# A change to a kernel

A Trainium2 kernel in raw Bass. Each change is traced through the code before it is run; then its result is given, and at the end why.

## The inputs

From the reference program:

~~~python
kernel_name = 'mk_adaln_attn_ffn_d1_seqx_r8_e2ea29'
~~~

The reference program's inputs, by name, type and shape:

~~~text
x: float32 [8, 128, 128]
fside_BxSxS_0: float32 [8, 128, 128]
itok_B_18_1004: int32 [8]
condB_tauraws: float32 [8]
cond_256: float32 [8, 32]
condB_bn2: float32 [8]
cond_1024: float32 [8, 128]
L0_cond_Wq: float32 [128, 128]
L0_cond_bq: float32 [128]
L0_cond_Wk: float32 [128, 128]
L0_cond_bk: float32 [128]
L0_cond_Wv: float32 [128, 128]
L0_cond_bv: float32 [128]
L0_cond_Wo: float32 [128, 128]
L0_cond_bo: float32 [128]
L0_cond_b_prev: float32 [1, 1, 128]
L0_cond_b_self: float32 [1, 1, 128]
L0_attn_wq: float32 [128, 128]
L0_attn_wkv: float32 [256, 128]
L0_attn_wo: float32 [128, 128]
L0_attn_gamma: float32 [128]
L0_attn_beta: float32 [128]
L0_cond2_tau_ctx: float32 []
L0_cond2_Wg: float32 [128, 256]
L0_cond2_bg: float32 [128]
L0_cond2_Wn1: float32 [32, 128]
L0_cond2_bn1: float32 [32]
L0_cond2_Wsoma: float32 [128, 128]
L0_cond2_bsoma: float32 [128]
L0_cond2_Wtemp: float32 [128, 128]
L0_cond2_btemp: float32 [128]
L0_cond2_Wout: float32 [128, 128]
L0_cond2_gamma: float32 [128]
L0_cond2_beta: float32 [128]
L0_ffn_W1: float32 [8, 128, 512]
L0_ffn_b1: float32 [8, 512]
L0_ffn_W2: float32 [8, 512, 128]
L0_ffn_b2: float32 [8, 128]
L0_ffn_Wr: float32 [128, 8]
L0_ffn_br: float32 [8]
~~~

## The kernel

This version passes the check below. Parts that the changes do not touch are left out, as marked.

~~~python
from contextlib import ExitStack
import concourse.bass as bass
from concourse import mybir
ALU = mybir.AluOpType
ACT = mybir.ActivationFunctionType
AX = mybir.AxisListType
F32 = mybir.dt.float32
BF16 = mybir.dt.bfloat16
I32 = mybir.dt.int32
U32 = mybir.dt.uint32
def fused_layer(nc, A, out):
    NB, T, D = A["x"].shape
    H = 16
    DH = D // H
    G = 4
    HALF = NB // 2
    HT = HALF * T
    NT = NB * T
# ... lines 19 to 28 left out
    with ctx:
        sb = lambda name, shape, dt=F32: ctx.enter_context(nc.sbuf_tensor("t_" + name, shape, dt))
        sem = lambda name: ctx.enter_context(nc.semaphore(name))
# ... lines 32 to 51 left out
        ecols = sb("ecols", [128, 8])
        EQ, EK, ES, EO, EWQ, EWK = range(6)
# ... lines 54 to 60 left out
        s2T = sb("s2T", [128, NT])
        qd = sb("qd", [128, NT])
        prodT = sb("prodT", [128, NT])
        Qv = sb("Qv", [128, G, NT])
        Ks = sb("Ks", [128, NT])
# ... lines 66 to 116 left out
        ctxT = s2T
        mod = sb("mod", [128, NB, ND])
        tempT = attnT
        somaT = qd
# ... lines 121 to 158 left out
        q_room = flat(Qv, "p g t -> p (g t)")
        w_room = flat(Qw, "p g t -> p (g t)")
        v_room = flat(v_pad, "p b h e -> p (b h e)")
        vw_room = flat(vw_pad, "p b h e -> p (b h e)")
        p_room = flat(P, "p n t -> p (n t)")
        cut3 = lambda room, at, n, m: room[:, at:at + n * m].rearrange("p (n m) -> p n m", n=n)
        NG = 4
        Gb = q_room[:, 0:NG * ND * D].rearrange("p (k d c) -> p k d c", k=NG, d=ND)
        gateT, h1T, oT = (v_room[:, i * NT:(i + 1) * NT] for i in range(3))
        h1T = h1T[0:NH1]
        o_raw = cut3(v_room, 3 * NT, NB, D)
        zs = cut3(p_room, 0, TILES, ROW)
        W1 = cut3(w_room, 0, NE, FF)
        W2 = W2_all[:]
        wgate = cut3(prodT[:], 0, NB, D)
        ys = cut3(vw_room, 0, TILES, D)
        hsT = cut3(vw_room, TILES * D, 2, FF)
        W1_tile = cut3(vw_room, TILES * D + 2 * FF, 2, FF)
        sel = cut3(Kw[:], 0, NB, T)
        xb = x_tok
        b_dram = dram("b_dram", (3, NE, D), BF16)
        z_dram = dram("z_dram", (TILES * 128, ROW))
        ps = [ctx.enter_context(nc.psum_tensor(f"ps{i}", [128, 512], F32)) for i in range(8)]
        NM = 3
        MAX_BANKS, SCORE_BANKS = ps[0:NM], ps[NM:2 * NM]
        ZS_CUTS = (0, 2, 7, TILES)
        zs_part = lambda i: sum(i >= c for c in ZS_CUTS[1:])
        UNITS = G * NB
        TICKS = UNITS // 2
        PD = 2
        GROUPS = (range(0, HALF), range(HALF, NB - 1), range(NB - 1, NB))
        LAG_SCORES, LAG_VALUES = 3, 4
        batch_at = lambda t, lag: (t - lag) // 2 if (t - lag) % 2 == 0 and 0 <= t - lag < TICKS else None
        evac_batch = lambda t: batch_at(t, LAG_VALUES + 1)
        norm_batch = lambda t: batch_at(t, LAG_VALUES + 2)
        HAND = (TICKS, TICKS + LAG_VALUES)
        WINDOW_AT = TICKS + 2
        window_batch = lambda t, lag: t - WINDOW_AT - lag if 0 <= t - WINDOW_AT - lag < NB else None
        TURNS = WINDOW_AT + NB + 2
# ... lines 198 to 207 stand in the diff
                order += [(f"pvtr_{b}", 6 + b % 2), (f"attnT_{b}", 6 + b % 2)]
            b = batch_at(t, LAG_VALUES)
            if b is not None:
                order += [(f"val_{b}", 6 + b % 2)]
            order += {7: [("vp_1", 6)], 9: [("ss_1", 7)], 11: [("wT", 6)], 13: [("bo", 7)], 15: [("wF", 6)]}.get(t, [])
            if t == HAND[0]:
                order += [("bw", 2), ("hq_0", 0), ("hk_0", 1), ("hv_0", 2)]
            if t == WINDOW_AT + 1:
                order += [("wO", 6)]
            if t == HAND[1]:
                order += [("hq_1", 6), ("hk_1", 7), ("hv_1", 6)]
            order += {HAND[1] + 2: [("wC1", 7)], HAND[1] + 3: [("wC2", 6)], HAND[1] + 4: [("wR", 7)],
                      FRONT_AT: [("x1T_0", 6)], FRONT_AT + 1: [("ctxT_0", 7), ("gate_0", 6)],
                      FRONT_AT + 2: [("h1_0", 7)]}.get(t, [])
            w = window_batch(t, 1)
            if w is not None:
                order += [(f"wval_{w}", 4 + w % 2)]
            w = window_batch(t, 2)
            if w is not None:
                order += [(f"y_{w}", 4 + w % 2)]
        later = ["mod_0", "x1T_1", "ctxT_1", "h1_1", "mod_1", "gate_1",
                 "tg_0", "o_0", "tg_1", "o_1", "tg_2", "oT_0", "o_2", "oT_1", "lg_0", "lg_1", "rank"]
        order += [(name, 6 + n % 2) for n, name in enumerate(later)]
        order += [("soma_0", 4), ("soma_1", 5)]
        job = {}
        served = [0] * 8
        for name, bank in order:
            job[name] = (bank, served[bank])
            served[bank] += 1
        bank_full = [sem(f"bank_full{i}") for i in range(8)]
        bank_read = [sem(f"bank_read{i}") for i in range(8)]
        bank_of = lambda name: ps[job[name][0]]
        def job_wait_free(eng, name):
            bank, n = job[name]
            if n:
                eng.wait_ge(bank_read[bank], n)
        def job_full(ins, name):
            ins.then_inc(bank_full[job[name][0]], 1)
# ... lines 246 to 249 left out
        def job_wait_read(eng, name):
            eng.wait_ge(bank_read[job[name][0]], job[name][1] + 1)
        ld_len, ld_wq, ld_wk, ld_wv = sem("ld_len"), sem("ld_wq"), sem("ld_wk"), sem("ld_wv")
        ld_s2 = [sem("ld_s2_0"), sem("ld_s2_1")]
# ... lines 254 to 258 left out
        consts_ready, mask_ready, pos_ready = sem("consts_ready"), sem("mask_ready"), sem("pos_ready")
# ... lines 260 to 263 left out
        qv_vector, qv_pool = sem("qv_vector"), sem("qv_pool")
# ... lines 265 to 268 left out
        dve_step, pool_step = sem("dve_step"), sem("pool_step")
# ... lines 270 to 299 left out
        piece = lambda buf, p: buf[..., PIECES[p][0] * T:(PIECES[p][-1] + 1) * T]
# ... lines 301 to 361 left out
        def _(pool):
# ... lines 363 to 368 left out
            pool.affine_select(ident[:], ident[:], pattern=[[1, 128]], compare_op=ALU.is_equal, fill=0.0,
                               base=0, channel_multiplier=-1).then_inc(consts_ready, 1)
# ... lines 371 to 379 left out
            def select_tokens(p):
                pool.wait_ge(valid_ready, 1)
                pool.wait_ge(consts_ready, 1)
# ... lines 383 to 385 left out
            def queries(p, gs):
                job_wait_read(pool, f"q_{p}")
                pool.wait_ge(colmask_ready, 1)
                for g in gs:
                    m = pool.tensor_scalar(piece(Qv[:, g, :], p), piece(qd, p), colmask[:, g:g + 1], None, ALU.mult)
                m.then_inc(qv_pool, 1)
# ... lines 392 to 400 left out
            queries(0, range(G - 1, G))
            zero_values(0)
            queries(1, range(G - 1, G))
            pool.wait_ge(consts_ready, 1)
            pool.tensor_copy(identb[:], ident[:]).then_inc(consts_ready, 1)
            count_values(0)
            select_tokens(2)
            queries(2, range(G - 2, G))
# ... lines 409 to 418 left out
            def between(b):
# ... lines 420 to 450 left out
                if b == 4:
                    pool.wait_ge(ld_g1, 32)
                    job_wait_full(pool, "trX_1")
# ... lines 454 to 482 left out
            def window_queries(half):
                job_wait_read(pool, f"hq_{half}")
                pool.tensor_scalar(cut(Qw[:, G - 1, :], half), cut(qd, half), colmask[:, G - 1:G], None,
# ... lines 486 to 492 left out
            job_wait_full(pool, "trS2_1")
# ... lines 494 to 520 left out
            job_wait_read(pool, "soma_1")
            cs = tokens_of(GROUPS[2])
            pool.tensor_tensor(gateT[:, cs], gateT[:, cs], somaT[:, cs], ALU.mult).then_inc(gated_soma_ready, 1)
            inverse_std(1, GROUPS[1])
            inverse_std(1, GROUPS[2])
            norm_z(0)
            norm_z(1)
            pool.wait_ge(slot_ready, 1)
            pool.wait_ge(gate_ready, 1)
            pool.wait_ge(z_ready, 2)
            pool.wait_ge(token_no, 1)
            pool.wait_ge(z_zeroed, 16)
            for b in range(NB):
                pool.indirect_dma_start(out=z_dram, out_offset=bass.IndirectOffsetOnAxis(slot[:, b:b + 1], 0),
                                        in_=rows[:, b, :], in_offset=None).then_inc(z_out, 16)
            for i in range(TILES):
                pool.wait_ge(y_read, i + 1)
                pool.indirect_dma_start(
                    out=out.rearrange("b s c -> (b s) c"),
                    out_offset=bass.IndirectOffsetOnAxis(zs[:, i, TOKEN:TOKEN + 1].bitcast(U32), 0),
                    in_=ys[:, i, :], in_offset=None, bounds_check=NT - 1, oob_is_err=False).then_inc(y_out, 16)
            pool.wait_ge(y_out, 16 * TILES)
        @block.tensor
        def _(pe):
            def transposes(name, src, count):
                job_wait_free(pe, name)
                for i in range(count):
                    m = pe.transpose(bank_of(name)[:, i * 128:(i + 1) * 128], src(i), ident[:])
                job_full(m, name)
            def dense(name, lhsT, rhs, cols_):
                job_wait_free(pe, name)
                job_full(pe.matmul(bank_of(name)[:, 0:cols_], lhsT, rhs, start=True, stop=True), name)
            def four_batches(name, half, lhsT, rhs, n):
                job_wait_free(pe, name)
                for i in range(HALF):
                    b = half * HALF + i
                    m = pe.matmul(bank_of(name)[:, i * n:(i + 1) * n], lhsT(b), rhs(b), start=True, stop=True)
                job_full(m, name)
            tok = lambda src: lambda b: src[:, b * T:(b + 1) * T]
            always = lambda ap: lambda b: ap
            def bias_columns():
                pe.wait_ge(consts_ready, 1)
                pe.wait_ge(ld_rows, 16 * NROWS)
                job_wait_free(pe, "rowsT")
                job_full(pe.transpose(bank_of("rowsT")[:, 0:NROWS], bias_rows[:], ident[0:NROWS, 0:NROWS]), "rowsT")
            def some_batches(name, batches, lhsT, rhs):
                job_wait_free(pe, name)
                for i, b in enumerate(batches):
                    m = pe.matmul(bank_of(name)[:, i * T:(i + 1) * T], lhsT(b), rhs(b), start=True, stop=True)
                job_full(m, name)
            def transpose_self(p):
                pe.wait_ge(ld_s2[p // 2], 16)
                transposes(f"trS2_{p}", lambda i: s2_tok[:, PIECES[p][i], :], len(PIECES[p]))
            def transpose_keys(p):
                pe.wait_ge(sel_ready, p + 1)
                pe.wait_ge(ld_x[p // 2], 16)
                some_batches(f"trX_{p}", PIECES[p], lambda b: x_tok[:, b, :], lambda b: sel[:, b, :])
            def input_biases():
                pe.wait_ge(ld_wq, 16)
                pe.wait_ge(ld_wk, 16)
                job_wait_read(pe, "rowsT")
                job_wait_free(pe, "bcols")
                bank = bank_of("bcols")
                pe.matmul(bank[:, EQ:EQ + 1], wqkv[:, 0, :], cols[:, BSELF:BSELF + 1], start=True, stop=True)
                pe.matmul(bank[:, EK:EK + 1], wqkv[:, 1, :], cols[:, BPREV:BPREV + 1], start=True, stop=True)
                job_full(pe.matmul(bank[:, ES:ES + 1], wqkv[:, 1, :], cols[:, BSELF:BSELF + 1], start=True, stop=True), "bcols")
            def project_q(p):
                job_wait_read(pe, f"trS2_{p}")
                dense(f"q_{p}", wqkv[:, 0, :], piece(s2T, p), len(PIECES[p]) * T)
            def project_k(p):
                job_wait_read(pe, f"trX_{p}")
                dense(f"k_{p}", wqkv[:, 1, :], piece(xT, p), len(PIECES[p]) * T)
            def project_self_k(half):
                job_wait_read(pe, f"trS2_{half + 1}")
                dense(f"ks_{half}", wqkv[:, 1, :], cut(s2T, half), HT)
            def project_self_v(half):
                pe.wait_ge(ld_wv, 16)
                four_batches(f"vs_{half}", half, tok(s2T), always(wqkv[:, 2, :]), D)
            def project_v(half):
                job_wait_read(pe, f"trX_{half + 1}")
                four_batches(f"vp_{half}", half, tok(xT), always(wqkv[:, 2, :]), D)
            def self_scores(half):
                job_wait_read(pe, f"ks_{half}")
                four_batches(f"ss_{half}", half, tok(prodT), always(headsum[:]), H)
            def row_scores_free(t):
                b = 2 * t // G
                p = piece_of(b)
                if 2 * t == PIECES[p][0] * G:
                    pe.wait_ge(qv_vector, p + 1)
                    pe.wait_ge(qv_pool, p + 1)
                    job_wait_read(pe, f"k_{p}")
                if t == 0:
                    for name in ("bcols", "q_0"):
                        job_wait_read(pe, name)
                if 2 * t + 1 >= NM:
# ... lines 616 to 625 stand in the diff
                b, s = u // G, strip(u % G)
                m = pe.matmul(MAX_BANKS[u % NM][:, g * T:(g + 1) * T], Qv[s, g, b * T:(b + 1) * T],
                              Ks[s, b * T:(b + 1) * T], start=True, stop=True)
                if g == G - 1:
                    m.then_inc(max_full, 1)
            def score(u, g):
                b, s = u // G, strip(u % G)
                pe.matmul(SCORE_BANKS[u % NM][:, g * T:(g + 1) * T], Ks[s, b * T:(b + 1) * T],
                          Qv[s, g, b * T:(b + 1) * T], start=(g == 0), stop=False)
            def both_scores(t):
                first, second = t < TICKS, 0 <= t - LAG_SCORES < TICKS
                if first:
                    row_scores_free(t)
                if second:
                    scores_free(t - LAG_SCORES)
                for g in range(G):
                    for i in range(2):
                        if first:
                            row_score(2 * t + i, g)
                        if second:
                            score(2 * (t - LAG_SCORES) + i, g)
            def scores_shifted(t):
                if t == 0:
                    pe.wait_ge(consts_ready, 2)
                pe.wait_ge(negm_ready, t + 1)
                for u in (2 * t, 2 * t + 1):
                    b, j = u // G, u % G
                    for g in range(G):
                        h = G * j + g
                        m = pe.matmul(SCORE_BANKS[u % NM][:, g * T:(g + 1) * T], negm[:, b, h:h + 1].broadcast_to([128, 128]),
                                      identb[:], start=False, stop=(g == G - 1))
                    m.then_inc(scores_full, 1)
            def values(t):
                b = 2 * t // G
                pe.wait_ge(scores_read, 2 * t + 2)
                if t % 2 == 0:
                    job_wait_free(pe, f"val_{b}")
                    if b % HALF == 0:
# ... lines 664 to 687 left out
            def window_biases():
# ... lines 689 to 692 left out
                added = ecols[:, EO:EO + 1]
# ... lines 694 to 773 left out
                transposes(f"x1T_{half}", lambda i: x1[:, half * HALF + i, :], HALF)
            def context(half):
                if half == 0:
                    pe.wait_ge(ema_ready, 1)
                by_batch(f"ctxT_{half}", half, [lambda b: x1[:, b, :]], [ema[:, 0, :]], T)
            def hidden(half):
                if half == 0:
                    job_wait_read(pe, "wC1")
                    job_wait_read(pe, "wC2")
                job_wait_read(pe, f"x1T_{half}")
                name = f"h1_{half}"
                job_wait_free(pe, name)
                job_full(pe.matmul(bank_of(name)[0:NH1, :], wn1T[:], cut(x1T, half), start=True, stop=True), name)
            def input_gate(half):
                if half == 0:
                    job_wait_read(pe, "wC1")
                job_wait_read(pe, f"ctxT_{half}")
                by_batch(f"gate_{half}", half, [tok(x1T), tok(ctxT)], [wC[:, 0, :], wC[:, 1, :]], D)
            def modulation(half):
                job_wait_read(pe, f"h1_{half}")
                by_batch(f"mod_{half}", half, [tok(h1T)], [wn2T[:]], ND)
            def soma(half):
                job_wait_read(pe, f"y_{NB - 2 + half}")
                dense(f"soma_{half}", wC[:, 2, :], cut(x1T, half), HT)
            def traces(b):
                pe.wait_ge(blend_vector, b + 1)
                pe.wait_ge(blend_pool, b + 1)
                if b == 0:
                    pe.wait_ge(window_read, UNITS)
                group = [b in batches for batches in GROUPS].index(True)
                i = b - GROUPS[group][0]
                for d in range(ND):
                    m = pe.matmul(ps[group][:, i * T:(i + 1) * T], Gb[:, b % NG, d, :],
                                  ema[:, 1 + d, :], start=(d == 0), stop=(d == ND - 1))
                m.then_inc(blend_used, 1)
            def gate_of(group):
                pe.wait_ge(traces_read, group + 1)
                cs = tokens_of(GROUPS[group])
                dense(f"tg_{group}", wC[:, 3, :], tempT[:, cs], cs.stop - cs.start)
# ... lines 813 to 828 stand in the diff
                if b is not None:
# ... lines 830 to 843 stand in the diff
                if t == 4:
                    project_self_k(1)
                if t == 5:
                    project_self_v(1)
                if 0 <= t - LAG_SCORES < TICKS:
                    scores_shifted(t - LAG_SCORES)
                if 0 <= t - LAG_VALUES < TICKS:
                    values(t - LAG_VALUES)
                if t == 7:
                    project_v(1)
                if t == 9:
                    self_scores(1)
                if t == 11:
                    weights_transposed()
                if t == 13:
                    output_biases()
                if t == 15:
                    weights_product()
                if b is not None:
                    pe.wait_ge(attn_ready, b + 1)
                    transposes(f"attnT_{b}", lambda k: attn[:, b % 2, :], 1)
                w = window_batch(t, 0)
                if w is not None:
                    window_scores(w)
                if t == HAND[0]:
                    window_biases()
                    project_window(0)
                    project_window_v(0)
                if t == WINDOW_AT + 1:
                    weights_window_out()
                if t == HAND[1]:
                    project_window(1)
                    project_window_v(1)
                if t == HAND[1] + 2:
                    trace_weights()
                if t == HAND[1] + 3:
                    small_weights()
                if t == HAND[1] + 4:
                    router_job()
# ... lines 883 to 968 left out
                              start=True, stop=False)
                    for c in range(FC):
                        m = pe.matmul(o, hsT[:, n % 2, c * 128:(c + 1) * 128],
                                      W2[:, bass.ds(e, 1), c, :].rearrange("p a f -> p (a f)"), start=False,
                                      stop=(c == FC - 1))
                    m.then_inc(y_full, 1)
        @block.scalar
        def _(act):
            col = lambda a: a.rearrange("(p o) -> p o", o=1)
            act.dma_start(len_i[:], A["itok_B_18_1004"].partition_broadcast(128)).then_inc(ld_len, 16)
            act.dma_start(wqkv[:, 0, :], A["L0_cond_Wq"]).then_inc(ld_wq, 16)
            flat_row = lambda a: a.rearrange("(o c) -> o c", o=1)
            for i, a in ((BQ, flat_row(A["L0_cond_bq"])), (BK, flat_row(A["L0_cond_bk"])),
                         (BPREV, A["L0_cond_b_prev"].rearrange("a b c -> (a b) c")),
                         (BSELF, A["L0_cond_b_self"].rearrange("a b c -> (a b) c"))):
                act.dma_start(bias_rows[i:i + 1, :], a).then_inc(ld_rows, 16)
            def evac(name, dst, bias=None, rows=128):
                add = {} if bias is None else {"bias": bias}
                job_wait_full(act, name)
                fn = ACT.Copy if bias is None else ACT.Identity
                job_read(act.activation(dst, bank_of(name)[0:rows, 0:dst.shape[-1]], fn, **add), name)
            def self_values(half):
                name = f"vs_{half}"
                job_wait_full(act, name)
                job_read(act.activation(v_self[:, batches_of(half), :].rearrange("p b (d h) -> p b h d", h=H),
                                        bank_of(name)[:, :].rearrange("p (b h d) -> p b h d", b=HALF, d=DH), ACT.Copy), name)
            def values_masked(half):
                name = f"vp_{half}"
                job_wait_full(act, name)
                act.wait_ge(vpad_zero, half + 1)
                for b in range(half * HALF, half * HALF + HALF):
                    src = bank_of(name)[:, (b % HALF) * D:(b % HALF + 1) * D].rearrange("p (h d) -> p h d", d=DH)
                    for odd in range(2):
                        m = act.activation(v_pad[:, b, odd:H:2, 16 * odd:16 * odd + DH], src[:, odd:H:2, :], ACT.Copy,
                                           scale=valid[:, b:b + 1])
                job_read(m, name)
            def queries(buf, half, g, done):
                m = act.activation(buf[:, g, half * HT:half * HT + HT], cut(qd, half), ACT.Copy, scale=colmask[:, g:g + 1])
# ... lines 1007 to 1018 stand in the diff
            def values_evac(b):
                if b >= 2:
                    job_wait_full(act, f"pvtr_{b - 2}")
                job_wait_full(act, f"val_{b}")
                job_read(act.copy(pv_sb[:, b % 2, :], bank_of(f"val_{b}")[:, 0:2 * T]), f"val_{b}")
            def window_weights(w):
                for j in range(G):
                    act.wait_ge(window_full, G * w + j + 1)
                    if w >= 2 and j == 0:
                        job_wait_full(act, f"wval_{w - 2}")
                    act.activation(P[:, (G * w + j) % NP, :], ps[j][:, :], ACT.Sigmoid, scale=SCALE).then_inc(window_read, 1)
            def window_projections(half):
                if half == 0:
                    job_wait_read(act, "bw")
                evac(f"hq_{half}", cut(qd, half), ecols[:, EWQ:EWQ + 1])
                evac(f"hk_{half}", cut(Kw, half), ecols[:, EWK:EWK + 1])
                job_wait_read(act, f"hq_{half}")
                queries(Qw, half, G - 2, qw_scalar)
            def gelu(name, buf, rows, bias, half):
                job_wait_full(act, name)
                job_read(act.activation(cut(buf, half), bank_of(name)[0:rows, :], ACT.Gelu,
                                        bias=cols[0:rows, bias:bias + 1]), name)
            def gate_sigmoid(half):
                bs = batches_of(half)
                job_wait_read(act, f"gate_{half}")
                act.activation(wgate[:, bs, :], wgate[:, bs, :], ACT.Sigmoid).then_inc(gate_sig, 1)
            def mod_sigmoid(half):
                bs = batches_of(half)
                job_wait_read(act, f"mod_{half}")
                act.activation(mod[:, bs, :], mod[:, bs, :], ACT.Sigmoid).then_inc(mod_sig, 1)
# ... lines 1049 to 1061 stand in the diff
                    evac("q_2", piece(qd, 2), ecols[:, EQ:EQ + 1])
                if t == 3:
                    evac("k_2", piece(Ks, 2), ecols[:, EK:EK + 1])
                if 0 <= t - LAG_SCORES < TICKS:
                    weights_of(2 * (t - LAG_SCORES))
                    weights_of(2 * (t - LAG_SCORES) + 1)
                if t == 5:
                    self_values(1)
                if t == 7:
                    values_masked(1)
                b = evac_batch(t)
                if b is not None:
                    values_evac(b)
                if t == EMA_AT:
                    act.wait_ge(tau_ready, 1)
                    act.wait_ge(diff_ready, 1)
                d = t - EMA_AT
                if 0 <= d <= ND:
                    m = act.activation(ema[:, d, :], diff[:], ACT.Exp, scale=tau2[:, d:d + 1])
                    if d == ND:
                        m.then_inc(ema_exp, 1)
                if t == EMA_AT + 4:
                    act.wait_ge(blend_sub, 1)
                    act.activation(blend[:], blend[:], ACT.Exp).then_inc(blend_exp, 1)
                if t >= 2 and t % 2 == 0 and t // 2 - 1 < NB:
                    b = t // 2 - 1
                    act.wait_ge(sshift_ready, b + 1)
                    if b == 0:
                        act.wait_ge(valid_ready, 2)
                    act.activation(w_self[:, b, :], sshift[:, b, :], ACT.Exp, scale=self_scale[:, b:b + 1]).then_inc(wself_ready, 1)
                b = norm_batch(t)
                if b is not None:
                    job_wait_full(act, f"attnT_{b}")
                    job_read(act.copy(attnT[:, b * T:(b + 1) * T], bank_of(f"attnT_{b}")[:, 0:T]), f"attnT_{b}")
                w = window_batch(t, 0)
                if w is not None:
                    window_weights(w)
                if t == HAND[0]:
                    window_projections(0)
                if t == HAND[1]:
                    window_projections(1)
                if t == FRONT_AT:
                    act.wait_ge(ld_c, 16 * 11)
                    evac("x1T_0", cut(x1T, 0))
                if t == FRONT_AT + 1:
                    evac("ctxT_0", cut(ctxT, 0))
# ... lines 1108 to 1110 left out
            evac("x1T_1", cut(x1T, 1))
            evac("ctxT_1", cut(ctxT, 1))
# ... lines 1113 to 1141 left out
            evac("oT_0", cut(oT, 0))
# ... lines 1143 to 1149 left out
            evac("oT_1", cut(oT, 1))
# ... lines 1151 to 1163 left out
        def _(dve):
            counts = {}
            def link(ins, s=dve_step):
                counts[id(s)] = counts.get(id(s), 0) + 1
                ins.then_inc(s, 1)
                dve.wait_ge(s, counts[id(s)])
            def link_job(ins, name):
                job_read(ins, name)
                job_wait_read(dve, name)
            def evac_transposes(name, dst):
                job_wait_full(dve, name)
                job_read(dve.tensor_copy(dst, bank_of(name)[:, 0:dst.shape[-1]]), name)
            dve.wait_ge(pos_ready, 2)
            dve.wait_ge(ld_len, 16)
            link(dve.tensor_copy(len_f[:], len_i[:]))
            link(dve.tensor_scalar(valid[:], len_f[:], pidx[:, 0:1], None, ALU.is_gt), valid_ready)
            def select_token_0(p):
                for b in PIECES[p]:
                    m = dve.scalar_tensor_tensor(sel[0:1, b, :], pos_row[:], len_f[0:1, b:b + 1], sel[0:1, b, :],
                                                 ALU.is_ge, ALU.add)
                m.then_inc(sel_ready, 1)
            def queries(buf, of, name, gs, done):
                job_wait_read(dve, name)
                for g in gs:
                    m = dve.tensor_scalar(of(buf[:, g, :]), of(qd), colmask[:, g:g + 1], None, ALU.mult)
                m.then_inc(done, 1)
            dve.wait_ge(consts_ready, 1)
            for b in PIECES[0]:
                m = dve.tensor_scalar(sel[:, b, :], ident[:], valid[:, b:b + 1], None, ALU.mult)
            link(m)
            select_token_0(0)
            job_wait_full(dve, "rowsT")
            job_read(dve.tensor_copy(cols[:, 0:NROWS], bank_of("rowsT")[:, 0:NROWS]), "rowsT")
            dve.wait_ge(mask_ready, 1)
            dve.tensor_reduce(colmask[:], headsum[:].rearrange("p (j g) -> p g j", g=G), AX.X, ALU.add).then_inc(colmask_ready, 1)
            job_wait_read(dve, "rowsT")
            job_wait_full(dve, "bcols")
            dve.tensor_tensor(ecols[:, EQ:EK + 1], bank_of("bcols")[:, EQ:EK + 1], cols[:, BQ:BK + 1], ALU.add)
            job_read(dve.tensor_tensor(ecols[:, ES:ES + 1], bank_of("bcols")[:, ES:ES + 1], cols[:, BK:BK + 1], ALU.add), "bcols")
            evac_transposes("trX_0", piece(xT, 0))
# ... lines 1204 to 1213 stand in the diff
                job_wait_full(dve, name)
                job_wait_read(dve, f"q_{half + 1}")
                job_read(dve.scalar_tensor_tensor(cut(prodT, half), bank_of(name)[:, :], ecols[:, ES:ES + 1], cut(qd, half),
                                                  ALU.add, ALU.mult), name)
            def self_sums(half):
                name = f"ss_{half}"
                job_wait_full(dve, name)
                job_read(dve.tensor_scalar(nself[:, batches_of(half), :].rearrange("p b h -> p (b h)"),
                                           bank_of(name)[:, 0:HALF * H], -1.0, None, ALU.mult), name)
            def row_max(t):
                dve.wait_ge(max_full, 2 * t + 2)
                for u in (2 * t, 2 * t + 1):
                    b, j = u // G, u % G
                    dve.tensor_reduce(mx[:, b, G * j:G * j + G], MAX_BANKS[u % NM][:, :].rearrange("p (g t) -> p g t", g=G),
                                      AX.X, ALU.max).then_inc(max_read, 1)
            def shift(t):
                b = 2 * t // G
                hs = slice(2 * t % G * G, 2 * t % G * G + 2 * G)
                if b % HALF == 0:
                    job_wait_read(dve, f"ss_{half_of(b)}")
                dve.wait_ge(max_read, 2 * t + 2)
                dve.scalar_tensor_tensor(negm[:, b, hs], mx[:, b, hs], -1.0, nself[:, b, hs], ALU.mult, ALU.min).then_inc(negm_ready, 1)
                if t % 2 == 1:
                    dve.wait_ge(negm_ready, t + 1)
                    dve.tensor_tensor(sshift[:, b, :], negm[:, b, :], nself[:, b, :], ALU.subtract).then_inc(sshift_ready, 1)
            def normalise(b):
                name = f"pvtr_{b}"
                k = b % 2
                pvt = bank_of(name)[:, 0:H * 16].rearrange("p (h e) -> p e h", e=16)
                dh = lambda ap: ap.rearrange("p (d h) -> p d h", h=H)
                dve.wait_ge(wself_ready, b + 1)
                dve.wait_ge(wv_ready, b + 1)
                job_wait_full(dve, name)
                link(dve.tensor_tensor(den[:, k, :], pvt[:, DH, :], w_self[:, b, :], ALU.add))
                dve.reciprocal(rden[:, k, :], den[:, k, :]).then_inc(rden_ready, 1)
                link_job(dve.tensor_tensor(dh(wv[:, k, :]), pvt[:, 0:DH, :], dh(wv[:, k, :]), ALU.add), name)
                dve.wait_ge(rden_ready, b + 1)
                dve.tensor_tensor(dh(attn[:, k, :]), dh(wv[:, k, :]), bc_mid(rden[:, k, :], DH), ALU.mult).then_inc(attn_ready, 1)
# ... lines 1252 to 1264 left out
            def output_biases():
# ... lines 1266 to 1268 left out
                job_read(dve.tensor_tensor(ecols[:, EO:EO + 1], bank[:, D:D + 1], cols[:, BO:BO + 1], ALU.add), "bo")
# ... lines 1270 to 1272 left out
            def window_biases():
# ... lines 1274 to 1276 left out
                job_read(dve.tensor_copy(ecols[:, EWQ:EWK + 1], bank[:, D:D + 2]), "bw")
# ... lines 1278 to 1311 left out
                link(dve.scalar_tensor_tensor(x1[:, b, :], x1[:, b, :], mv[:, b, 0:1], gamma1[:], ALU.subtract, ALU.mult))
                dve.scalar_tensor_tensor(x1[:, b, :], x1[:, b, :], rstd[:, b:b + 1], xb[:, b, :], ALU.mult, ALU.add)\
                    .then_inc(x1_ready, 1)
            def gate_sums(half):
                name = f"gate_{half}"
                bs = batches_of(half)
                job_wait_full(dve, name)
                job_read(dve.tensor_tensor(wgate[:, bs, :], bank_of(name)[:, :].rearrange("p (b c) -> p b c", b=HALF),
                                           bc_mid(bg_bc[:], HALF), ALU.add), name)
            def mod_sums(half):
                bs = batches_of(half)
                name = f"mod_{half}"
                job_wait_full(dve, name)
                job_read(dve.tensor_tensor(mod[:, bs, :], bank_of(name)[:, 0:HALF * ND].rearrange("p (b c) -> p b c", b=HALF),
                                           bc_mid(bn2_bc[:], HALF), ALU.add), name)
            def gated_inputs(half):
                bs = batches_of(half)
                dve.wait_ge(gate_sig, half + 1)
                dve.tensor_tensor(wgate[:, bs, :], wgate[:, bs, :], x1[:, bs, :], ALU.mult).then_inc(gated_ready, 1)
            def modulate(half):
                bs = batches_of(half)
                dve.wait_ge(mod_sig, half + 1)
                dve.tensor_scalar(mod[:, bs, :], mod[:, bs, :], 0.5, None, ALU.add).then_inc(mod_ready, 1)
            def blended(b):
                if b % HALF == 0:
                    dve.wait_ge(gated_ready, half_of(b) + 1)
                    dve.wait_ge(mod_ready, half_of(b) + 1)
                if b >= NG:
                    dve.wait_ge(blend_used, b - NG + 1)
                for d in range(ND - PD):
                    m = dve.scalar_tensor_tensor(Gb[:, b % NG, d, :], wgate[:, b, :], mod[:, b, d:d + 1],
                                                 blend[:, d, :], ALU.mult, ALU.mult)
                m.then_inc(blend_vector, 1)
            def gated_soma(group):
                cs = tokens_of(GROUPS[group])
                job_wait_read(dve, f"tg_{group}")
                job_wait_read(dve, f"soma_{half_of(GROUPS[group][0])}")
                dve.tensor_tensor(gateT[:, cs], gateT[:, cs], somaT[:, cs], ALU.mult).then_inc(gated_soma_ready, 1)
            for t in range(TURNS):
# ... lines 1351 to 1356 stand in the diff
                    decays()
                    dve.wait_ge(sel_diag, 2)
# ... lines 1359 to 1366 stand in the diff
                if t == 4:
# ... lines 1368 to 1375 stand in the diff
                if t == 9:
                    self_sums(1)
                    shift(8)
                if t == 11:
                    weights_in()
                if t == 13:
                    output_biases()
                if t == 15:
                    weights_product()
                if 2 <= t < TICKS and t != 8:
                    shift(t)
                if t == HAND[0]:
                    window_biases()
                    queries(Qw, lambda a: cut(a, 0), "hq_0", range(G - 2), qw_vector)
                    window_v(0)
                if t == HAND[0] + 1:
                    dve.wait_ge(ld_c, 16 * 11)
                    dve.tensor_scalar(wr_g[:], wr[:], gb2[:, 0:1], None, ALU.mult).then_inc(wrg_ready, 1)
                    dve.wait_ge(blend_sum, 1)
                    dve.reciprocal(bl_small[:], bl_small[:]).then_inc(blend_inv, 1)
                if t == WINDOW_AT + 1:
                    job_wait_full(dve, "wO")
                    job_read(dve.tensor_copy(woT[:], bank_of("wO")[:, 0:D]), "wO")
                if t == HAND[1]:
                    queries(Qw, lambda a: cut(a, 1), "hq_1", range(G - 2), qw_vector)
                    window_v(1)
                if t == HAND[1] + 2:
                    job_wait_full(dve, "wC1")
                    job_read(dve.tensor_copy(wC[:, 0:4, :].rearrange("p g c -> p (g c)"), bank_of("wC1")[:, :]), "wC1")
                if t == HAND[1] + 3:
                    job_wait_full(dve, "wC2")
                    bank = bank_of("wC2")
                    dve.tensor_copy(wC[:, 4, :], bank[:, 0:128])
                    dve.tensor_copy(wn1T[:], bank[:, 128:128 + NH1])
                    dve.tensor_copy(wn2T[:], bank[0:NH1, 160:160 + ND])
                    job_read(dve.tensor_copy(b1T[:].rearrange("p e c -> p (e c)"), bank[:, 256:256 + NE * FC]), "wC2")
                if t == HAND[1] + 4:
                    job_wait_full(dve, "wR")
                    dve.tensor_tensor(br_bc[:], bank_of("wR")[:, NE:2 * NE], br_bc[:], ALU.add)
# ... lines 1415 to 1522 left out
~~~

## The check

Each version is built for the chip and then run in the instruction-level simulator with its race detector on. The run must end, and the outputs must be finite and agree with the reference within bounds. A version can fail by a data race, a semaphore race, a deadlock, NaN or inf, wrong values, a read of memory that it has not written, or a refusal by the build. The simulator fills memory that was never written with NaN and refuses most reads of bytes that still belong to an earlier tile.

## Change 1, to the kernel above

~~~diff
--- before.py
+++ after.py
@@ -198,10 +198,10 @@
         FRONT_AT = WINDOW_AT + HALF + 3
         PIECES = (range(0, 2), range(2, HALF), range(HALF, NB))
         piece_of = lambda b: [b in batches for batches in PIECES].index(True)
-        order = [("rowsT", 0), ("trS2_0", 6), ("bcols", 0), ("trS2_1", 6), ("q_0", 1), ("trX_0", 7), ("k_0", 3),
-                 ("q_1", 5), ("trX_1", 7), ("k_1", 4)]
-        order += [("ks_0", 5), ("trS2_2", 6), ("vs_0", 3), ("trX_2", 7), ("ss_0", 5), ("vp_0", 4), ("q_2", 6),
-                  ("k_2", 7), ("ks_1", 7), ("vs_1", 7)]
+        order = [("trS2_0", 6), ("rowsT", 0), ("trX_0", 7), ("bcols", 0), ("q_0", 1), ("k_0", 3), ("trS2_1", 6),
+                 ("trX_1", 7)]
+        order += [("q_1", 5), ("ks_0", 4), ("k_1", 3), ("vs_0", 5), ("trS2_2", 6), ("ss_0", 4), ("vp_0", 3),
+                  ("trX_2", 7), ("q_2", 6), ("k_2", 7), ("ks_1", 7), ("vs_1", 7)]
         for t in range(TURNS):
             b = norm_batch(t)
             if b is not None:
@@ -616,10 +616,10 @@
                     pe.wait_ge(max_read, 2 * t + 2 - NM)
             def scores_free(t):
                 if t == 0:
-                    for name in ("vs_0", "vp_0"):
+                    for name in ("vp_0", "ss_0"):
                         job_wait_read(pe, name)
                 if t == 1:
-                    job_wait_read(pe, "ss_0")
+                    job_wait_read(pe, "vs_0")
                 if 2 * t + 1 >= NM:
                     pe.wait_ge(scores_read, 2 * t + 2 - NM)
             def row_score(u, g):
@@ -813,16 +813,14 @@
             def output_of(group):
                 pe.wait_ge(gated_soma_ready, group + 1)
                 by_batch(f"o_{group}", None, [tok(gateT)], [wC[:, 4, :]], D, GROUPS[group])
+            transpose_self(0)
             bias_columns()
-            transpose_self(0)
+            transpose_keys(0)
             input_biases()
+            project_q(0)
+            project_k(0)
             transpose_self(1)
-            project_q(0)
-            transpose_keys(0)
-            project_k(0)
-            project_q(1)
             transpose_keys(1)
-            project_k(1)
             for t in range(TURNS):
                 both_scores(t)
                 b = norm_batch(t)
@@ -830,14 +828,16 @@
                     job_wait_read(pe, f"val_{b}")
                     transposes(f"pvtr_{b}", lambda k: pv_sb[:, b % 2, k * 128:(k + 1) * 128], 2)
                 if t == 0:
+                    project_q(1)
                     project_self_k(0)
+                if t == 1:
+                    project_k(1)
+                    project_self_v(0)
                     transpose_self(2)
-                if t == 1:
-                    project_self_v(0)
-                    transpose_keys(2)
                 if t == 2:
                     self_scores(0)
                     project_v(0)
+                    transpose_keys(2)
                     project_q(2)
                 if t == 3:
                     project_k(2)
@@ -1007,12 +1007,10 @@
                 if done is not None:
                     m.then_inc(done, 1)
             evac("trS2_0", piece(s2T, 0))
-            evac("trS2_1", piece(s2T, 1))
             job_wait_read(act, "bcols")
             evac("q_0", piece(qd, 0), ecols[:, EQ:EQ + 1])
             evac("k_0", piece(Ks, 0), ecols[:, EK:EK + 1])
-            evac("q_1", piece(qd, 1), ecols[:, EQ:EQ + 1])
-            evac("k_1", piece(Ks, 1), ecols[:, EK:EK + 1])
+            evac("trS2_1", piece(s2T, 1))
             def weights_of(u):
                 act.wait_ge(scores_full, u + 1)
                 act.activation(P[:, u % NP, :], SCORE_BANKS[u % NM][:, :], ACT.Exp, scale=SCALE).then_inc(scores_read, 1)
@@ -1049,13 +1047,15 @@
             EMA_AT = LAG_SCORES + 3
             for t in range(TURNS):
                 if t == 0:
-                    evac("trS2_2", piece(s2T, 2))
+                    evac("q_1", piece(qd, 1), ecols[:, EQ:EQ + 1])
                     act.wait_ge(tau_abs, 1)
                     act.activation(tau2[:], tau2[:], ACT.Exp, scale=-1.0).then_inc(tau_exp, 1)
                     act.wait_ge(tau_exp, 1)
                     act.activation(tau2[:], tau2[:], ACT.Ln, bias=1.0).then_inc(tau_exp, 1)
                 if t == 1:
+                    evac("k_1", piece(Ks, 1), ecols[:, EK:EK + 1])
                     self_values(0)
+                    evac("trS2_2", piece(s2T, 2))
                 if t == 2:
                     act.wait_ge(valid_ready, 1)
                     values_masked(0)
@@ -1204,10 +1204,9 @@
             dve.wait_ge(sel_diag, 1)
             select_token_0(1)
             dve.wait_ge(colmask_ready, 1)
+            job_wait_read(dve, "bcols")
             queries(Qv, lambda a: piece(a, 0), "q_0", range(G - 1), qv_vector)
             evac_transposes("trX_1", piece(xT, 1))
-            job_wait_read(dve, "bcols")
-            queries(Qv, lambda a: piece(a, 1), "q_1", range(G - 1), qv_vector)
             dve.tensor_scalar(self_scale[:], len_f[:], 0.5, SCALE, ALU.is_gt, ALU.mult).then_inc(valid_ready, 1)
             def self_products(half):
                 name = f"ks_{half}"
@@ -1351,6 +1350,8 @@
                 b = norm_batch(t)
                 if b is not None:
                     normalise(b)
+                if t == 5:
+                    self_products(1)
                 if t < TICKS:
                     row_max(t)
                 if t == 0:
@@ -1359,8 +1360,9 @@
                     select_token_0(2)
                 if t == 1:
                     self_products(0)
+                    queries(Qv, lambda a: piece(a, 1), "q_1", range(G - 1), qv_vector)
+                if t == 2:
                     evac_transposes("trX_2", piece(xT, 2))
-                if t == 2:
                     self_sums(0)
                     shift(0)
                     shift(1)
@@ -1368,8 +1370,6 @@
                     queries(Qv, lambda a: piece(a, 2), "q_2", range(G - 2), qv_vector)
                     dve.wait_ge(tau_exp, 2)
                     link(dve.scalar_tensor_tensor(tau2[:], tau[:], -1.0, tau2[:], ALU.mult, ALU.subtract), tau_ready)
-                if t == 5:
-                    self_products(1)
                 if t == 7:
                     dve.wait_ge(ld_blend, 16)
                     dve.tensor_reduce(bl_small[:], blend[:].rearrange("p d c -> p c d"), AX.X, ALU.max).then_inc(blend_max, 1)
~~~

### Trace

1. The diff, hunk by hunk.
 - `order`: new bank and serial assignment for the opening jobs: trS2_0 (6,0), rowsT (0,0), trX_0 (7,0), bcols (0,1), q_0 (1,0), k_0 (3,0), trS2_1 (6,1), trX_1 (7,1), q_1 (5,0), ks_0 (4,0), k_1 (3,1), vs_0 (5,1), trS2_2 (6,2), ss_0 (4,1), vp_0 (3,2), trX_2 (7,2), q_2 (6,3), k_2 (7,3), ks_1 (7,4), vs_1 (7,5).
 - `scores_free`: waits on vp_0, ss_0, then vs_0.
 - PE prologue: `transpose_self(0)` now precedes `bias_columns()`; q_1 and k_1 leave the prologue.
 - PE turns 0 to 2: q_1, k_1, vs_0, trS2_2 and trX_2 are re-placed.
 - ACT prologue and turns 0 and 1: q_1, k_1 and trS2_2 evacuations move.
 - DVE prologue: `job_wait_read(dve, "bcols")` moves up, the piece 1 queries leave.
 - DVE turns: `self_products(1)` before `row_max(5)`; piece 1 queries at turn 1; trX_2 evacuated at turn 2.

2. Does PE issue its jobs in the listed order? Prologue: trS2_0, rowsT, trX_0, bcols, q_0, k_0, trS2_1, trX_1. Turn 0: q_1, ks_0. Turn 1: k_1, vs_0, trS2_2. Turn 2: ss_0, vp_0, trX_2, q_2. Turn 3: k_2. Turns 4 and 5: ks_1, vs_1. Per bank this matches the serial numbers above, so `job_full` counts line up.

3. Do the readers release banks in serial order? Bank 3: k_0, k_1, vp_0, all by ACT, in that order. Bank 4: ks_0, ss_0, both DVE. Bank 5: q_1, vs_0, both ACT. Bank 6: trS2_0, trS2_1, trS2_2, q_2, all ACT. Bank 7: trX_0, trX_1, trX_2 by DVE, k_2 by ACT, ks_1 by DVE, vs_1 by ACT; the mixed readers are separated by `job_wait_free` on PE, since k_2 is written only after count 3, and ks_1 only after 4. No count is met by another reader's increment.

4. Do scores land in banks still holding a job? With NM = 3, score tick 0 has units 0 and 1 in banks 3 and 4. `for name in ("vp_0", "ss_0")` waits for bank_read[3] at 3 and bank_read[4] at 2. Tick 1 has units 2 and 3 in banks 5 and 3; `job_wait_read(pe, "vs_0")` waits for bank_read[5] at 2, and `scores_read` at 2·1+2−3 = 1 covers unit 0 in bank 3. Later ticks use the unchanged rotation. Row scores at turn 0 use banks 0 and 1, covered by the waits on bcols and q_0.

5. Can the moved piece 1 work arrive late? With NB = 8 (HALF·T fills a 512-column bank at T = 128), piece 1 is batches 2 and 3, first used at turn 4, where 2t = 8 = `PIECES[1][0] * G`. There PE waits for qv_vector 2, qv_pool 2 and k_1's read. DVE produces qv_vector 2 at turn 1, Pool after q_1 is read, ACT reads k_1 at turn 1. These are all upstream of turn 4, so the reads of Qv and Ks are ordered.

6. Is there a cycle at turns 0 to 2? PE finishes row scores 0 from q_0 and k_0, with nothing from q_1 or k_1. It then issues q_1, needing trS2_1's read, which ACT does before its loop. ACT reads q_1 first in turn 0, then waits for `tau_abs`, whose producer lines are left out. Pool's `queries(1, ...)` follows q_1 and lets Pool reach `select_tokens(2)`. DVE waits for sel_diag 2 at turn 0 only after `row_max(0)`. PE's k_1 at turn 1 needs k_0 and trX_1 read; vs_0 needs q_1 read. Turn 2 on DVE waits for trX_2 before `self_sums(0)`, while PE's trX_2 needs sel_ready 3 (DVE turn 0) and follows vp_0, which needs k_1 read (ACT turn 1). No printed wait points back.

7. Does `self_products(1)` before `row_max(5)` block? It waits for ks_1, issued by PE at turn 4 once k_2 is read at ACT turn 3. PE's turn 4 row scores need max_read at 7, supplied by DVE turn 3. This one is free of a loop. For `self_products(0)`, DVE already waited for q_0 in the piece 0 queries and waits for q_1 inside; `ecols[:, ES]` is covered by the moved bcols wait.

8. What did the old head of the PE stream supply besides its job? `bias_columns()` starts with `pe.wait_ge(consts_ready, 1)`. That wait covered every later read of `ident`. In the old order it preceded `transpose_self(0)`.

9. What does `transpose_self(0)` wait for itself? It has `pe.wait_ge(ld_s2[p // 2], 16)`, so ld_s2_0 at 16. Then `transposes` calls `job_wait_free(pe, "trS2_0")`; the job is (6,0), and `if n:` with n = 0 gives no wait. It then issues `pe.transpose(bank_of(name)[:, i * 128:(i + 1) * 128], src(i), ident[:])` for i = 0 and 1. Neither names consts_ready.

10. Who writes `ident`? Pool does, with `pool.affine_select(ident[:], ident[:], ...).then_inc(consts_ready, 1)`, an in-place write on another engine. Could ld_s2_0 carry that order? It counts the load of `s2_tok`; its issuing line is left out, and nothing printed makes that load wait for Pool's select. The Trainium skill's architecture page says engines run independent streams that meet only through semaphores, so being early in Pool's program orders nothing against PE.

11. Do other new first uses have the same gap? `bias_columns()` comes second and waits for consts_ready 1, so it and everything behind it are ordered. `transpose_keys(0)` uses `sel` under sel_ready 1. The exposed accesses are exactly the two transposes of trS2_0: 128×128 reads of `ident` against Pool's write of the same bytes. The following wait on PE comes too late to order them.

12. Weighing. Bank serials, releases, score bank handovers and wait cycles hold on the printed lines. The missing edge in steps 8 to 10 exists on every schedule, at PE's first instruction. If the load lands before Pool finishes, the read could also meet unwritten or half-built bytes, but the unordered pair itself is likely from the printed lines. The forecast is a race report on `ident` between Pool's `affine_select` and PE's first transpose.

Verdict before the run: it fails with a data race (chance of passing: 5 in 100).

### Result

The version failed with a data race.

~~~text
RaceCondition: Single-core race (core 0)
READ(t_ident) without proper synchronization with prior op WRITE(t_ident) which is Pool instruction #7, but this READ is only synchronized with Pool instructions through #4.
Prior Instruction I-107 :  PL TensorScalarAffineSelect wait:S[pool_step]>=1 out=[dt.float32@t_ident_set:[[128, 128], [1, 128]]] in=[R[Pool_zero], dt.float32@t_ident_set:[[128, 128], [1, 128]]] base=0 pattern=[[1, 128]] channel_multiplier=-1 compare_op=AluOpType.is_equal fill_value=nan  update:S[consts_ready]++1
Current Instruction I-443 :  PE Matmult wait:S[ld_s2_0]>=16 out=[dt.float32@ps6_set:[[512, 128], [1, 128]]] in=[dt.float32@t_ident_set:[[128, 128], [1, 128]], dt.float32@t_rows_set:[[2064, 128], [1, 128]]] start_tensor_calc=True stop_tensor_calc=True is_transpose=True tile_size=(128, 128) tile_position=(0, 0) 
~~~

## Trying a fix

Steps 8 to 11 found it: PE I-443 reads t_ident after only ld_s2_0 at 16, synchronised through Pool #4, while Pool #7, I-107, writes it. PE needs consts_ready at 1 before transpose_self(0); waiting there keeps the new job order. Later printed uses follow a wait.

~~~diff
--- before.py
+++ after.py
@@ -814,4 +814,5 @@
                 pe.wait_ge(gated_soma_ready, group + 1)
                 by_batch(f"o_{group}", None, [tok(gateT)], [wC[:, 4, :]], D, GROUPS[group])
+            pe.wait_ge(consts_ready, 1)
             transpose_self(0)
             bias_columns()
~~~

I-107 itself increments consts_ready, so the wait puts both transposes of trS2_0, and all later PE reads of ident, behind it. The select waits for pool_step, on Pool's own chain, and likely for nothing from PE, so no cycle is expected. No job serial changes. The remaining risk is a second fault in the moved piece 1 work, hidden by this early report, for instance in left-out lines; the printed bank handovers of turns 0 to 5 hold. Chance of passing: 84 in 100.

The patched version passed the check.

The pass confirms that the added wait removes the reported race and that the printed reordering brings no second reported fault; the patched version was not run on a chip. The patch cures the fault and keeps the whole change. It gives up only a start of PE's first transposes before Pool's select is done. The same wait inside `transposes`, before its loop, would also order them. The forecast guessed from left-out lines that the select needs nothing from PE.

## Why change 1 failed

Before the change, `bias_columns()` stood first on PE, so its `pe.wait_ge(consts_ready, 1)` protected the later transposes too. The change puts `transpose_self(0)` ahead of that wait, and nothing else orders its reads of `ident` after the select. The rule comes from the message and from the Trainium skill's architecture page: engines meet only through semaphores, and unsynchronised access to the same memory is a real hazard. A chip could read an unfinished identity and get wrong transposes of `s2_tok`.

The trace in hindsight. The forecast was right, and by the reported cause. Steps 8 to 10 decided it, and they hold. Recounted: trS2_0 is job (6,0) and makes 2 transposes; turn 4 begins piece 1 at 2t = 8; the `max_read` count that PE waits for there is 7.

The result settles step 10's question whether `ld_s2_0` carries the order: it does not reach the select. Step 6 rested on left-out lines for the producer of `tau_abs`. The pass of the patched version, which leaves the reordering in place, supports steps 2 to 7 in the simulator.

To carry over. When a reordering moves a job ahead of another on the same engine, list the waits inside the job that used to come before it. Check whether the moved job touches anything that only those waits ordered, constants such as an identity matrix included.
